# A change to a kernel

A Trainium2 kernel in Tile for eight cores. Each change is traced through the code before it is run; then its result is given, and at the end why.

## The inputs

From the reference program:

~~~python
kernel_name = 'mk_seq_postln_d1_jaxref_r4_d93ed7'
~~~

The reference program's inputs, by name, type and shape, before any split over the cores:

~~~text
L0_attn_x: bfloat16 [2, 2048, 256]
L0_attn_w_dw: bfloat16 [256, 3]
L0_attn_w_pw: bfloat16 [256, 256]
L0_attn_w_qkv: bfloat16 [768, 256]
L0_attn_w_o: bfloat16 [256, 256]
L0_attn_w_gate: bfloat16 [256, 256]
L0_attn_b_gate: bfloat16 [256]
L0_attn_ln_g: bfloat16 [256]
L0_attn_ln_b: bfloat16 [256]
L0_attn_w_moe_gate: bfloat16 [4, 256]
L0_attn_w1: bfloat16 [4, 1024, 256]
L0_attn_b1: bfloat16 [4, 1024]
L0_attn_w2: bfloat16 [4, 256, 1024]
L0_attn_b2: bfloat16 [4, 256]
L0_ffn_W_router: bfloat16 [256, 8]
L0_ffn_b_router: bfloat16 [8]
L0_ffn_W1: bfloat16 [8, 256, 1024]
L0_ffn_b1: bfloat16 [8, 1024]
L0_ffn_W2: bfloat16 [8, 1024, 256]
L0_ffn_b2: bfloat16 [8, 256]
~~~

## The kernel

This version passes the check below. Parts that the changes do not touch are left out, as marked.

~~~python
import numpy as np
import ml_dtypes
import concourse.bass as bass
from concourse import mybir
from concourse.libnrt import PhysicalAddress, logical_to_physical_core_id
from concourse.kernels.custom_comms.operand import get_peer_info
BF = mybir.dt.bfloat16
F32 = mybir.dt.float32
I32 = mybir.dt.int32
U32 = mybir.dt.uint32
ACT = mybir.ActivationFunctionType
ALU = mybir.AluOpType
AX = mybir.AxisListType
ENGT = mybir.EngineType
NOSYNC = mybir.DependencyInfo(mybir.DependencyClass.NoSync, mybir.DependencyReason.DATA)
ALL8 = [list(range(8))]
NPBF = ml_dtypes.bfloat16
T = 512
NB = 4
D = 256
HB = 2
HT = 256
def input_shard_spec():
    return {
        "L0_attn_w1": (("core_a", "core_b"), "hbm", None),
        "L0_attn_w2": (("core_a", "core_b"), None, "hbm"),
    }
def _tables():
    inv = 1.0 / 10000.0 ** (np.arange(0, 16, 2, dtype=np.float64) / 16)
    pos = np.arange(2048, dtype=np.float64)
    th = pos[None, :] * inv[:, None]
    d = np.arange(128)
    i = (d % 16) // 2
# ... lines 34 to 42 left out
    bd = bd.reshape(128, 136)
    causal = (np.arange(128)[:, None] <= np.arange(128)[None, :]).astype(np.float32)
    ident = np.eye(128)
    z = np.zeros((128, 128))
    rot = np.zeros((128, 128))
    for q in range(64):
        rot[2 * q + 1, 2 * q] = -1.0
        rot[2 * q, 2 * q + 1] = 1.0
    id2 = np.concatenate([ident, rot], axis=1)
    con1 = np.concatenate(
        [np.tile(causal, (1, 4)), np.tile((causal - 1) * 1e30, (1, 4)), bd, bd], axis=1
    )
    con2 = np.concatenate(
        [
            z, ident, z,
            np.triu(np.ones((128, 128)), 1),
            np.ones((128, 128)),
            np.arange(1, 257)[None, :].repeat(128, 0),
            np.stack([np.arange(1, 129), np.zeros(128)], 1)[:, None, :].repeat(8, 1).reshape(128, 16),
            np.stack([np.arange(129, 257), np.zeros(128)], 1)[:, None, :].repeat(8, 1).reshape(128, 16),
        ],
        axis=1,
    )
    even = ((d // 16) % 2 == 0).astype(np.float32)
    conf = np.concatenate([ident, np.arange(8)[None, :].repeat(128, 0)], axis=1).astype(np.float32)
    pc = np.zeros((8, 128, 12), np.float32)
    for p in range(8):
        pc[p, :, 0] = 0.0 if p % 4 == 0 else 1.0
        pc[p, :, 1] = 1.0 - pc[p, :, 0]
        pc[p, :, 2] = even
        pc[p, :, 3] = 1 - even
        for r in range(8):
            pc[p, :, 4 + r] = 1.0 if (r // 4 == p // 4 and r < p) else 0.0
    return cs.astype(NPBF), id2.astype(NPBF), con1.astype(NPBF), con2.astype(NPBF), conf, pc
def _peer(arm, q):
    ph = logical_to_physical_core_id(arm.logical - arm.logical % 8 + q, arm.node_id_4)
    return PhysicalAddress.from_phys(ph, node_id=arm.node_id_4)
def _engines(src, dst):
    return bin(get_peer_info(src, dst).peer_dma_mask).count("1")
def kernel(tc, ins, outs):
    from contextlib import ExitStack
    with ExitStack() as es:
        _body(tc, ins, outs, es)
def _body(tc, ins, outs, es):
    nc = tc.nc
    V, S, G, PE = nc.vector, nc.scalar, nc.gpsimd, nc.tensor
# ... lines 89 to 94 left out
    pc_d = nc.inline_tensor(pc_np.reshape(8 * 128, 12), name="pc_tab")
    cp = es.enter_context(tc.sbuf_pool(name="cp", bufs=1))
    wk = es.enter_context(tc.sbuf_pool(name="wk", bufs=2))
    ps = es.enter_context(tc.psum_pool(name="ps", bufs=1))
    def ct(shape, dt, name, tag=None):
        return cp.tile(shape, dt, name=name, tag=tag or name)
    def wt(shape, dt, name, tag=None, bufs=2):
        return wk.tile(shape, dt, name=name, tag=tag or name, bufs=bufs)
    def pmm(shape, dt=F32):
        return ps.tile(shape, dt, name="mm", tag="mm", bufs=3)
    def ptr(shape, dt=BF):
        return ps.tile(shape, dt, name="tr", tag="tr", bufs=3)
    def pacc(shape, dt=F32):
        return ps.tile(shape, dt, name="acc", tag="acc", bufs=1)
    def pfa(shape, dt=F32):
        return ps.tile(shape, dt, name="fa", tag="fa", bufs=1)
    def behind(m, first):
        tc.add_manual_dep(m.ins, first.ins.name, NOSYNC, reason="first write of the bank")
    pid = nc.sync.partition_id()
    x = ins["L0_attn_x"].rearrange("b t d -> (b t) d")
# ... lines 115 to 160 left out
    br_b = ct([128, 8], BF, "br_b")
    nc.sync.dma_start(out=br_b[:], in_=ins["L0_ffn_b_router"].rearrange("(a d) -> a d", a=1).to_broadcast([128, 8]))
    ident = idt[:, 0:128]
    rot = idt[:, 128:256]
    cmask = con1[:, 0:512]
    negm = con1[:, 512:1024]
    bd2 = con1[:, 1024:1296]
    ones_r0 = con1[:, 0:128]
    id0 = con2[:, 0:384]
    tri = con2[:, 384:512]
    ones128 = con2[:, 512:640]
    iota1 = con2[:, 640:896]
    tokc = con2[:, 896:928].rearrange("p (a e two) -> p a e two", a=2, two=2)
    identf = conf[:, 0:128]
# ... lines 175 to 185 left out
    for _ in range(10):
        PE.matmul(wu[:], zbf[:, 0:128], zbf[:], start=True, stop=True)
    wdf = ct([128, 2, 3], F32, "wdf")
    V.tensor_copy(wdf[:], wdw[:])
    wpd = ct([128, 3, 2, D], BF, "wpd")
    tp = ptr([128, 2, 2, 128])
    for k in range(2):
        for b in range(2):
            PE.transpose(tp[:, k, b, :], wpn[:, b, k * 128 : k * 128 + 128], ident)
    for k in range(2):
        for j in range(3):
            src = tp[:, k].rearrange("p b t -> p (b t)")
            if (k * 3 + j) % 2 == 0:
                V.tensor_scalar(wpd[:, j, k, :], src, wdf[:, k, j : j + 1], None, ALU.mult)
            else:
                S.activation(wpd[:, j, k, :], src, ACT.Copy, scale=wdf[:, k, j : j + 1])
    wqT = ct([128, 2, 768], BF, "wqT", "wqT")
    wrT = ct([128, 2, 512], BF, "wrT")
    def qkw(which):
        lo = which * 2
        for mat, dst, eng in ((ident, wqT, V.tensor_copy), (rot, wrT, S.copy)):
            if which == 2 and mat is rot:
                continue
            tp = ptr([128, 2, 2, 128], F32)
            for k in range(2):
                for b in range(2):
                    PE.matmul(tp[:, k, b, :], wqn[:, lo + b, k * 128 : k * 128 + 128], mat, start=True, stop=True)
            eng(dst[:, :, lo * 128 : lo * 128 + 256], tp[:].rearrange("p k b t -> p k (b t)"))
# ... lines 214 to 238 left out
    W8a = ct([128, 8, 1024], BF, "W8a")
    W8b = ct([128, 8, 1024], BF, "W8b")
    def share(i):
        tp = ptr([128, 1024])
        if i == 0:
            for k in range(2):
                for fb in range(4):
                    PE.transpose(tp[:, k * 512 + fb * 128 : k * 512 + fb * 128 + 128], w1s[:, fb, k * 128 : k * 128 + 128], ident)
        else:
            for fb in range(4):
                for k in range(2):
                    PE.transpose(tp[:, fb * 256 + k * 128 : fb * 256 + k * 128 + 128], w2s[:, k, fb * 128 : fb * 128 + 128], ident)
        V.tensor_copy(wsh[:, i, 0:512], tp[:, 0:512])
        S.copy(wsh[:, i, 512:1024], tp[:, 512:1024])
    def share_send(i):
        dst = (W8a, W8b)[i]
        with tc.collective(replica_groups=ALL8, shared_outs=[dst[:]], sems=1) as cc:
            inc = cc.remote_dma_broadcast_einops(dst[:], wsh[:, i, :], remote_sem=cc.sems[0], repeat="R p f -> S p R f")
            cc.wait_inc(cc.sems[0], inc, acquire=[dst[:]])
# ... lines 258 to 291 left out
        p_ = pacc([128, D])
# ... lines 293 to 302 left out
    def state(n):
        p_ = pacc([128, 2, 136])
        for c in range(2):
            for b in range(n):
                PE.matmul(p_[:, c, :], kt[:, b, c * 128 : c * 128 + 128], va[:, b, c * 8 : c * 8 + 8, :].rearrange("p h m -> p (h m)"), start=(b == 0), stop=(b == n - 1))
        return p_
    p_ = state(NB)
# ... lines 310 to 324 left out
        p_ = state(j + 1)
# ... lines 326 to 334 left out
    vc = ct([128, 128], F32, "vc")
# ... lines 336 to 340 left out
    wr = ct([128, 2, 8], F32, "wr")
    V.tensor_copy(wr[:], wr_b[:])
    br = ct([128, 8], F32, "br")
# ... lines 344 to 348 left out
        p_ = pmm([128, D])
# ... lines 350 to 354 left out
    hT = ct([128, 2, T], BF, "hT", "xT")
    gw = ct([128, NB, 4], F32, "gw")
    acc = ct([128, NB, D], F32, "acc")
    gwp = ct([128, NB, 128], BF, "gwp")
    G.memset(gwp[:].rearrange("p b e -> p (b e)"), 0.0)
    def rstd(mv, n):
        rs = wt([128, n], F32, "brs%d" % n)
        V.tensor_scalar(rs[:], mv, 1e-5, None, ALU.add)
        G.tensor_tensor(rs[:], rs[:], nhalf[:, 0:n], ALU.pow)
        return rs
    def stats(mv, src):
        st = wt([128, 6], F32, "bst")
        V.bn_stats(st[:], src)
        V.bn_aggr(mv, st[:])
    A = {}
    def blk(b):
        return slice(b * 128, b * 128 + 128)
# ... lines 372 to 394 left out
    for c in range(2):
        V.tensor_tensor(
            sp[:, c * 136 : c * 136 + 136].rearrange("p (h m) -> p h m", m=17),
            bd2[:, 0:136].rearrange("p (h m) -> p h m", m=17),
            pre[:, c * 17 : c * 17 + 17].unsqueeze(1).to_broadcast([128, 8, 17]),
            ALU.mult,
        )
    w1f = ct([128, 16, 1024], BF, "w1f")
    w2f = ct([128, 64, D], BF, "w2f")
    V.tensor_copy(w1f[0:1, :, 0], W8b[0:1, 7, 0:16])
    V.tensor_copy(w2f[0:1, 0:64:8, 0], W8b[0:1, 6, 0:8])
    for e in range(8):
        nc.sync.dma_start(out=w1f[:, e * 2 : e * 2 + 2, :], in_=ins["L0_ffn_W1"][e].rearrange("(k p) f -> p k f", p=128))
        nc.sync.dma_start(out=w2f[:, e * 8 : e * 8 + 8, :], in_=ins["L0_ffn_W2"][e].rearrange("(b p) d -> p b d", p=128))
    def values(b):
        bs = blk(b)
        sT = A["sT", b]
        av = (pacc if b % 2 == 0 else pfa)([128, 272])
        first = PE.matmul(av[:], ident, zbf[:, 0:272], start=True, stop=False, skip_group_check=True)
        if b > 0:
            for c in range(2):
                PE.matmul(av[:, c * 136 : c * 136 + 136], qT[:, c, bs], sl[:, b - 1, c * 136 : c * 136 + 136], start=False, stop=False, skip_group_check=True)
        for i in range(4):
            for c in range(2):
                for j in range(2):
                    h = c * 8 + i * 2 + j
                    PE.matmul(av[:, h * 17 : h * 17 + 17], sT[:, i, (c * 2 + j) * 128 : (c * 2 + j) * 128 + 128], va[:, b, h, :], start=False, stop=False, skip_group_check=True)
        for c in range(2):
            PE.matmul(av[:, c * 136 : c * 136 + 136], qT[:, c, bs], sp[:, c * 136 : c * 136 + 136], start=False, stop=(c == 1), skip_group_check=True)
        avv = av[:].rearrange("p (h m) -> p h m", m=17)
        rd = wt([128, 16], F32, "rd")
        V.tensor_scalar(rd[:], avv[:, :, 16], 1e-6, None, ALU.add)
        V.reciprocal(rd[:], rd[:])
        at = wt([128, 16, 16], BF, "at")
        V.tensor_tensor(at[:], avv[:, :, 0:16], rd[:].unsqueeze(2).to_broadcast([128, 16, 16]), ALU.mult)
        A["at", b] = at
    def output(b):
        at = A["at", b]
        tp = ptr([128, 2, 128])
        for k in range(2):
            PE.transpose(tp[:, k, :], at[:].rearrange("p h m -> p (h m)")[:, k * 128 : k * 128 + 128], ident)
        aT = wt([128, 2, 128], BF, "aT")
        S.copy(aT[:], tp[:])
        po = pmm([128, 2, D])
        for k in range(2):
            PE.matmul(po[:, 0, :], aT[:, k, :], woT[:, k, :], start=(k == 0), stop=(k == 1), skip_group_check=True)
        for k in range(2):
            PE.matmul(po[:, 1, k * 128 : k * 128 + 128], x1T[:, k, 1 + b * 128 : 129 + b * 128], ident, start=True, stop=True, skip_group_check=True)
        go = wt([128, D], F32, "go", "rpz")
        V.scalar_tensor_tensor(go[:], gate[:, b, :], 1.0, po[:, 0, :], ALU.add, ALU.mult)
        V.tensor_tensor(x2[:, b, :], go[:], po[:, 1, :], ALU.add)
        if b % 2 == 0:
            A["mv", b // 2] = wt([128, 2, 2], F32, "bmv")
        stats(A["mv", b // 2][:, b % 2, :], x2[:, b, :])
    def hidden(hf):
        mv = A["mv", hf]
        rs = rstd(mv[:, :, 1], 2)
        nb = wt([128, 2], F32, "nb")
        V.scalar_tensor_tensor(nb[:], mv[:, :, 0], -1.0, rs[:], ALU.mult, ALU.mult)
        for i in range(2):
            b = hf * HB + i
            bs = blk(b)
            xh = wt([128, D], BF, "xh")
            if i == 0:
                S.activation(xh[:], x2[:, b, :], ACT.Identity, bias=nb[:, i : i + 1], scale=rs[:, i : i + 1])
            else:
                V.tensor_scalar(xh[:], x2[:, b, :], rs[:, i : i + 1], nb[:, i : i + 1], ALU.mult, ALU.add)
            tp = ptr([128, 2, 128])
            for k in range(2):
                PE.transpose(tp[:, k, :], xh[:, k * 128 : k * 128 + 128], ident)
            V.tensor_scalar(hT[:, 0, bs], tp[:, 0, :], vc[:, 112:113], vc[:, 114:115], ALU.mult, ALU.add)
            S.activation(hT[:, 1, bs], tp[:, 1, :], ACT.Identity, bias=vc[:, 115:116], scale=vc[:, 113:114])
    def gating(hf):
        b0 = hf * HB
        bb = slice(b0, b0 + 2)
        lp = ptr([128, 2, 4], F32)
        for i in range(2):
            for k in range(2):
                PE.matmul(lp[:, i, :], hT[:, k, (b0 + i) * 128 : (b0 + i) * 128 + 128], wmg[:, k, :], start=(k == 0), stop=(k == 1))
        mx = wt([128, 2], F32, "mx")
        V.tensor_reduce(mx[:], lp[:], AX.X, ALU.max)
        lg = wt([128, 2, 4], F32, "lg")
        V.tensor_tensor(lg[:], lp[:], mx[:].unsqueeze(2).to_broadcast([128, 2, 4]), ALU.subtract)
        th = wt([128, 2, 4], F32, "th")
        S.activation(th[:], lg[:], ACT.Tanh, scale=0.5)
        de = wt([128, 2, 4], F32, "de")
        V.tensor_scalar(de[:], th[:], -1.0, 1.0, ALU.mult, ALU.add)
        V.reciprocal(de[:], de[:])
        ex = wt([128, 2, 4], F32, "ex")
        V.scalar_tensor_tensor(ex[:], th[:], 1.0, de[:], ALU.add, ALU.mult)
        sm = wt([128, 2], F32, "sm")
        V.tensor_reduce(sm[:], ex[:], AX.X, ALU.add)
        V.reciprocal(sm[:], sm[:])
        V.tensor_tensor(gw[:, bb, :], ex[:], sm[:].unsqueeze(2).to_broadcast([128, 2, 4]), ALU.mult)
        V.tensor_copy(gwp[:, bb, 0:4], gw[:, bb, :])
        tp = ptr([128, 2, 128])
        for i in range(2):
            PE.transpose(tp[:, i, :], gwp[:, b0 + i, :], ident)
        gT = wt([128, 2, 128], BF, "gT")
        S.copy(gT[:], tp[:])
        p_ = pmm([128, 2, D])
        for i in range(2):
            PE.matmul(p_[:, i, :], gT[:, i, :], b2a[:], start=True, stop=False)
            PE.matmul(p_[:, i, :], ident, x_tok[:, b0 + i, :], start=False, stop=True)
        for i in range(2):
            V.tensor_tensor(acc[:, b0 + i, :], p_[:, i, :], x2[:, b0 + i, :], ALU.add)
    hids = {}
    def moe1(hf, e):
        t0 = hf * HT
        hid = wt([128, 8, HT], BF, "hid", "st4", 4)
        for fp in range(4):
            p_ = pmm([128, 2, HT])
            for u in range(2):
                fb = fp * 2 + u
                R, fi = 2 * e + fb // 4, fb % 4
                for k in range(2):
                    PE.matmul(p_[:, u, :], W8a[:, R, k * 512 + fi * 128 : k * 512 + fi * 128 + 128], hT[:, k, t0 : t0 + HT], start=(k == 0), stop=(k == 1))
                S.activation(hid[:, fb, :], p_[:, u, :], ACT.Silu, bias=vc[:, e * 8 + fb : e * 8 + fb + 1])
        hids[hf, e] = hid
    def moe2(hf, e):
        hid = hids.pop((hf, e))
        y = pacc([128, 2, D])
        for i in range(2):
            b = hf * HB + i
            for fb in range(8):
                R, fi = 2 * e + fb // 4, fb % 4
                PE.matmul(y[:, i, :], hid[:, fb, i * 128 : i * 128 + 128], W8b[:, R, fi * 256 : fi * 256 + 256], start=(fb == 0), stop=(fb == 7))
            V.scalar_tensor_tensor(acc[:, b, :], y[:, i, :], gw[:, b, e : e + 1], acc[:, b, :], ALU.mult, ALU.add)
    x3 = ct([128, NB, D], F32, "x3", "kTm")
    x3b = ct([128, NB, D], BF, "x3b", "qT")
    wgt = ct([128, NB, 8], F32, "wgt")
    mine = ct([128, NB, D], BF, "mine", "kt")
    ENG = {"P": (PE, ENGT.PE), "A": (S, ENGT.Activation), "V": (V, ENGT.DVE)}
    yTs = ct([128, 3, 2, HT], BF, "yTs", "wqT")
    G.memset(yTs[:].rearrange("p i a b -> p (i a b)"), 0.0)
    TW = ct([128, 2, 2, 8, 2], BF, "TW")
    for hf in range(2):
        G.tensor_copy(TW[:, hf], tokc)
    regs = {}
    for key, (eng, _) in ENG.items():
# ... lines 535 to 538 left out
        st = eng.alloc_register("st" + key)
        eng.reg_mov(st, 256 if key == "A" else 128)
        regs[key] = (one, two, st)
    def normed(hf, dst):
        b0 = hf * HB
        mv = wt([128, 2, 2], F32, "bmv2")
        for i in range(2):
            stats(mv[:, i, :], acc[:, b0 + i, :])
        rs = rstd(mv[:, :, 1], 2)
        for i in range(2):
            V.tensor_scalar(dst[:, b0 + i, :], acc[:, b0 + i, :], mv[:, i, 0:1], rs[:, i : i + 1], ALU.subtract, ALU.mult)
    def route(hf):
        b0 = hf * HB
        normed(hf, x3)
        m8 = wt([128, 2, 8], F32, "m8")
        i8 = wt([128, 2, 8], U32, "i8")
        for i in range(2):
            b = b0 + i
            G.tensor_copy(x3b[:, b, :], x3[:, b, :])
            tpf = ptr([128, 2, 128], F32)
            for k in range(2):
                PE.transpose(tpf[:, k, :], x3[:, b, k * 128 : k * 128 + 128], identf)
            x3Tf = wt([128, 2, 128], F32, "x3Tf", "rpt")
            S.copy(x3Tf[:], tpf[:])
            lp = ptr([128, 8], F32)
            for k in range(2):
                PE.matmul(lp[:], x3Tf[:, k, :], wr[:, k, :], start=(k == 0), stop=(k == 1))
            lo = wt([128, 8], F32, "lo")
            V.tensor_tensor(lo[:], lp[:], br[:], ALU.add)
            V.max(m8[:, i, :], lo[:])
            V.max_index(i8[:, i, :], m8[:, i, :], lo[:])
        i8f = wt([128, 2, 2], F32, "i8f")
        V.tensor_copy(i8f[:], i8[:, :, 0:2])
        df = wt([128, 2], F32, "df")
        V.tensor_tensor(df[:], m8[:, :, 1], m8[:, :, 0], ALU.subtract)
        tt = wt([128, 2], F32, "tt")
        S.activation(tt[:], df[:], ACT.Tanh, scale=0.5)
        ww = wt([128, 2, 2], F32, "ww")
        V.tensor_scalar(ww[:, :, 1], tt[:], 0.5, 0.5, ALU.mult, ALU.add)
        V.tensor_scalar(ww[:, :, 0], tt[:], -0.5, 0.5, ALU.mult, ALU.add)
        wa = wt([128, 2, 2, 8], F32, "wa")
        for i in range(2):
            for j in range(2):
                V.tensor_scalar(wa[:, j, i, :], iota8, i8f[:, i, j : j + 1], ww[:, i, j : j + 1], ALU.is_equal, ALU.mult)
        V.tensor_tensor(wgt[:, b0 : b0 + 2, :], wa[:, 0], wa[:, 1], ALU.add)
        M = wt([128, 2, 8], BF, "M")
        V.tensor_scalar(M[:], wgt[:, b0 : b0 + 2, :], 0.0, None, ALU.is_gt)
        cn = ptr([128, 8], F32)
        for i in range(2):
            PE.matmul(cn[:], ones128, M[:, i, :], start=(i == 0), stop=(i == 1))
        rk = ptr([128, 2, 8], F32)
        PE.matmul(rk[:].rearrange("p a e -> p (a e)"), tri, M[:].rearrange("p a e -> p (a e)"), start=True, stop=False, skip_group_check=True)
        PE.matmul(rk[:, 1, :], ones128, M[:, 0, :], start=False, stop=True, skip_group_check=True)
        cnt = wt([1, 16], I32, "cnt")
        V.tensor_scalar(cnt[:, 0:8], cn[0:1, :], 1.0, None, ALU.max)
        ov = wt([1, 8], F32, "ov")
        V.tensor_scalar(ov[:], cn[0:1, :], 128.0, 127.0, ALU.is_gt, ALU.mult)
        V.tensor_scalar(cnt[:, 8:16], ov[:], 1.0, None, ALU.add)
        r1 = wt([128, 2, 8], F32, "r1")
        V.scalar_tensor_tensor(r1[:], rk[:], 1.0, M[:], ALU.add, ALU.mult)
        V.tensor_copy(TW[:, hf, :, :, 1], wgt[:, b0 : b0 + 2, :])
        sh = {}
        for key, (eng, et) in ENG.items():
            one, two, st = regs[key]
            _, v = nc.values_load_multi_w_load_instructions(cnt[0:1, 0:16], engines=(et,), min_val=1, max_val=256, skip_runtime_bounds_check_because="counts of 256 tokens, at least one")
            r0 = hf * 16
            for g in range(0, 8, 4):
                eng.move_shape([eng.shape_register(r0 + g + i) for i in range(4)], [[(one, v[g + i]), (one, one), (one, one), (one, one)] for i in range(4)])
                w = v[0:8] if key == "A" else v[8:16]
                eng.move_shape([eng.shape_register(r0 + 8 + g + i) for i in range(4)], [[(one, w[g + i]), (st, two), (one, one), (one, one)] for i in range(4)])
            sh[key] = [(eng.shape_register(r0 + e), eng.shape_register(r0 + 8 + e)) for e in range(8)]
        tw = wt([128, 2, 8, 2], F32, "tw")
        return {"r1": r1, "sh": sh, "tw": tw, "hf": hf}
    def gather(q, e):
        hf, sh, r1 = q["hf"], q["sh"], q["r1"]
        b0 = hf * HB
        P = wt([128, 2, HT], BF, "P", "rp0", 4)
        for tb in range(2):
            V.tensor_scalar(P[:, tb, :], iota1, r1[:, tb, e : e + 1], None, ALU.is_equal)
        xp = ptr([128, 2, HT], F32)
        for k in range(2):
            for tb in range(2):
                PE.matmul(xp[:, k, :].shape_from_register(sh["P"][e][0]), x3b[:, b0 + tb, k * 128 : k * 128 + 128], P[:, tb, :].shape_from_register(sh["P"][e][0]), start=(tb == 0), stop=(tb == 1))
        xe = wt([128, 2, HT], BF, "xe", "rp1", 3)
        S.activation(xe[:].shape_from_register(sh["A"][e][1]), xp[:].shape_from_register(sh["A"][e][1]), ACT.Copy)
        twp = ptr([128, 2, 2], F32)
        for sb in range(2):
            for tb in range(2):
                PE.matmul(twp[:, sb, :], P[:, tb, sb * 128 : sb * 128 + 128], TW[:, hf, tb, e, :], start=(tb == 0), stop=(tb == 1))
        V.tensor_copy(q["tw"][:, :, e, :], twp[:])
        q["xe", e] = xe
    def up(q, e):
        hf, sh, tw, xe = q["hf"], q["sh"], q["tw"], q["xe", e]
        n1 = {k: sh[k][e][0] for k in sh}
        hid = wt([128, 8, HT], BF, "hid", "st4", 4)
        for fp in range(4):
            p_ = pmm([128, 2, HT])
            for u in range(2):
                fb = fp * 2 + u
                for k in range(2):
                    PE.matmul(p_[:, u, :].shape_from_register(n1["P"]), w1f[:, e * 2 + k, fb * 128 : fb * 128 + 128], xe[:, k, :].shape_from_register(n1["P"]), start=(k == 0), stop=(k == 1))
                bias = vc[:, 32 + e * 8 + fb : 33 + e * 8 + fb]
                if u == 0:
                    S.activation(hid[:, fb, :].shape_from_register(n1["A"]), p_[:, u, :].shape_from_register(n1["A"]), ACT.Relu, bias=bias)
                else:
                    V.tensor_scalar(hid[:, fb, :].shape_from_register(n1["V"]), p_[:, u, :].shape_from_register(n1["V"]), bias, 0.0, ALU.add, ALU.max)
        PT = wt([128, HT], BF, "PT", None, 4)
        V.tensor_scalar(PT[:], iota1, tw[:, 0, e, 0:1], tw[:, 0, e, 1:2], ALU.is_equal, ALU.mult)
        PT2 = wt([128, HT], BF, "PT2", None, 4)
        G.tensor_scalar(PT2[:], iota1, tw[:, 1, e, 0:1], tw[:, 1, e, 1:2], ALU.is_equal, ALU.mult)
        q["up", e] = (hid, PT, PT2)
    def down(q, e):
        sh = q["sh"]
        hid = q["up", e][0]
        n1 = {k: sh[k][e][0] for k in sh}
        yT = yTs[:, e % 3]
        yp = pacc([128, 2, HT])
        for k in range(2):
            for fb in range(8):
                PE.matmul(yp[:, k, :].shape_from_register(n1["P"]), w2f[:, e * 8 + fb, k * 128 : k * 128 + 128], hid[:, fb, :].shape_from_register(n1["P"]), start=(fb == 0), stop=(fb == 7))
            bias = vc[:, 96 + e * 2 + k : 97 + e * 2 + k]
            if k == 0:
                S.activation(yT[:, k, :].shape_from_register(n1["A"]), yp[:, k, :].shape_from_register(n1["A"]), ACT.Identity, bias=bias)
            else:
                V.tensor_scalar(yT[:, k, :].shape_from_register(n1["V"]), yp[:, k, :].shape_from_register(n1["V"]), bias, None, ALU.add)
    def comb(q, e):
        sh = q["sh"]
        n2 = {k: sh[k][e][1] for k in sh}
        _, PT, PT2 = q["up", e]
        yT = yTs[:, e % 3]
        if e == 0:
            q["fa"] = pfa([128, 2, D])
            PE.matmul(q["fa"][:].rearrange("p a d -> p (a d)"), zbf[:, 0:128], zbf[:], start=True, stop=False, skip_group_check=True)
        fa = q["fa"]
        ys = ptr([128, 2, 2, 128], F32)
        for k in range(2):
            PE.matmul(ys[:, 0, k, :], yT[:, k, 0:128], ident, start=True, stop=True)
        for k in range(2):
            PE.matmul(ys[:, 1].shape_from_register(n2["P"]), yT[:, k, 128:256], id0[:, 128 - 128 * k : 384 - 128 * k].rearrange("p (a s) -> p a s", a=2).shape_from_register(n2["P"]), start=(k == 0), stop=(k == 1))
        yb = wt([128, 2, 2, 128], BF, "yb", "rpm")
        S.copy(yb[:, 0], ys[:, 0])
        V.tensor_copy(yb[:, 1].shape_from_register(n2["V"]), ys[:, 1].shape_from_register(n2["V"]))
        for tb in range(2):
            PE.matmul(fa[:, tb, :], PT[:, tb * 128 : tb * 128 + 128], yb[:, 0].rearrange("p a s -> p (a s)"), start=False, stop=False, skip_group_check=True)
            PE.matmul(fa[:, tb, :].rearrange("p (a s) -> p a s", a=2).shape_from_register(n2["P"]), PT2[:, tb * 128 : tb * 128 + 128], yb[:, 1].shape_from_register(n2["P"]), start=False, stop=(e == 7), skip_group_check=True)
    allo = W8a[:].rearrange("p r (b d) -> p r b d", b=NB)
    orow = outs[0].rearrange("b (r c p) d -> p (b r) c d", r=4, c=NB, p=128)
    def finish(q):
        hf, fa = q["hf"], q["fa"]
        b0 = hf * HB
        bb = slice(b0, b0 + 2)
        for tb in range(2):
            V.tensor_tensor(acc[:, b0 + tb, :], fa[:, tb, :], x3[:, b0 + tb, :], ALU.add)
        normed(hf, mine)
        G.tensor_copy(allo[:, 0, bb], mine[:, bb])
        with tc.collective(replica_groups=ALL8, shared_outs=[allo[:, :, bb]], sems=1, alternate_barrier_sems=(hf == 1)) as cc:
            for arm in tc.SwitchCoreId([ENGT.Pool], n=256):
                r = arm.logical % 8
                if r != 0:
                    me = get_peer_info(arm.pa, _peer(arm, 0))
                    cc.remote_dma(allo[:, r, bb], mine[:, bb], remote_sem=cc.sems[0], pid=me.peer_pid, routing_id=me.peer_routing_id, dma_engine_mask=me.peer_dma_mask)
                else:
                    cc.wait_entry_barrier(synchronizes=[allo[:, :, bb]])
                    cc.wait_inc(cc.sems[0], sum(_engines(_peer(arm, q_), arm.pa) for q_ in range(1, 8)), acquire=[allo[:, :, bb]])
        for c in range(b0, b0 + 2):
            nc.sync.dma_start(out=orow[:, :, c, :], in_=allo[:, :, c])
    values(0)
    values(1)
    output(0)
    output(1)
    values(2)
    hidden(0)
    values(3)
    output(2)
    moe1(0, 0)
    output(3)
    gating(0)
    hidden(1)
    Q = {}
    stages = [lambda i: gather(Q[i // 8], i % 8), lambda i: up(Q[i // 8], i % 8), lambda i: down(Q[i // 8], i % 8), lambda i: comb(Q[i // 8], i % 8)]
    lag = [2, 1, 0, -1]
    def step(i):
        for f, d in zip(stages, lag):
            if 0 <= i + d < 16:
                f(i + d)
    for e in range(1, 4):
        moe1(0, e)
        if e == 1:
            gating(1)
        moe2(0, e - 1)
    moe1(1, 0)
    moe2(0, 3)
    Q[0] = route(0)
    moe1(1, 1)
    moe2(1, 0)
    step(-2)
    moe1(1, 2)
    moe2(1, 1)
    step(-1)
    moe1(1, 3)
    moe2(1, 2)
    step(0)
    moe2(1, 3)
    Q[1] = route(1)
    for i in range(1, 17):
        step(i)
        if i == 8:
            finish(Q[0])
    finish(Q[1])
~~~

## The check

Each version is built for the chip and then run in the instruction-level simulator with its race detector on. The run must end, and the outputs must be finite and agree with the reference within bounds. A version can fail by a data race, a semaphore race, a deadlock, NaN or inf, wrong values, a read of memory that it has not written, or a refusal by the build. The simulator fills memory that was never written with NaN and refuses most reads of bytes that still belong to an earlier tile. Tile gives a tile its slot at its first write; tiles of one tag take their slots in the order in which the code first writes them, while other ready work may be reordered; a deadlock over slots is found when the kernel is built.

## Change 1, to the kernel above

~~~diff
--- before.py
+++ after.py
@@ -103,9 +103,9 @@
     def pmm(shape, dt=F32):
         return ps.tile(shape, dt, name="mm", tag="mm", bufs=3)
     def ptr(shape, dt=BF):
-        return ps.tile(shape, dt, name="tr", tag="tr", bufs=3)
+        return ps.tile(shape, dt, name="tr", tag="tr", bufs=2)
     def pacc(shape, dt=F32):
-        return ps.tile(shape, dt, name="acc", tag="acc", bufs=1)
+        return ps.tile(shape, dt, name="acc", tag="acc", bufs=2)
     def pfa(shape, dt=F32):
         return ps.tile(shape, dt, name="fa", tag="fa", bufs=1)
     def behind(m, first):
@@ -498,27 +498,31 @@
             PE.matmul(p_[:, i, :], ident, x_tok[:, b0 + i, :], start=False, stop=True)
         for i in range(2):
             V.tensor_tensor(acc[:, b0 + i, :], p_[:, i, :], x2[:, b0 + i, :], ALU.add)
-    hids = {}
-    def moe1(hf, e):
+    H = {}
+    def moe_up(m, c):
+        hf, e = divmod(m, 4)
         t0 = hf * HT
-        hid = wt([128, 8, HT], BF, "hid", "st4", 4)
-        for fp in range(4):
-            p_ = pmm([128, 2, HT])
-            for u in range(2):
-                fb = fp * 2 + u
-                R, fi = 2 * e + fb // 4, fb % 4
-                for k in range(2):
-                    PE.matmul(p_[:, u, :], W8a[:, R, k * 512 + fi * 128 : k * 512 + fi * 128 + 128], hT[:, k, t0 : t0 + HT], start=(k == 0), stop=(k == 1))
-                S.activation(hid[:, fb, :], p_[:, u, :], ACT.Silu, bias=vc[:, e * 8 + fb : e * 8 + fb + 1])
-        hids[hf, e] = hid
-    def moe2(hf, e):
-        hid = hids.pop((hf, e))
-        y = pacc([128, 2, D])
-        for i in range(2):
-            b = hf * HB + i
-            for fb in range(8):
-                R, fi = 2 * e + fb // 4, fb % 4
-                PE.matmul(y[:, i, :], hid[:, fb, i * 128 : i * 128 + 128], W8b[:, R, fi * 256 : fi * 256 + 256], start=(fb == 0), stop=(fb == 7))
+        if c == 0:
+            H[m] = wt([128, 8, HT], BF, "hid", "st4", 4)
+        hid = H[m]
+        p_ = pmm([128, 2, HT])
+        for u in range(2):
+            fb = c * 2 + u
+            R, fi = 2 * e + fb // 4, fb % 4
+            for k in range(2):
+                PE.matmul(p_[:, u, :], W8a[:, R, k * 512 + fi * 128 : k * 512 + fi * 128 + 128], hT[:, k, t0 : t0 + HT], start=(k == 0), stop=(k == 1))
+            S.activation(hid[:, fb, :], p_[:, u, :], ACT.Silu, bias=vc[:, e * 8 + fb : e * 8 + fb + 1])
+    def moe_down(m, c):
+        hf, e = divmod(m, 4)
+        if c == 0:
+            H["y", m] = pacc([128, 2, D])
+        hid, y = H[m], H["y", m]
+        i = c // 2
+        b = hf * HB + i
+        for fb in range(c % 2 * 4, c % 2 * 4 + 4):
+            R, fi = 2 * e + fb // 4, fb % 4
+            PE.matmul(y[:, i, :], hid[:, fb, i * 128 : i * 128 + 128], W8b[:, R, fi * 256 : fi * 256 + 256], start=(fb == 0), stop=(fb == 7))
+        if c % 2 == 1:
             V.scalar_tensor_tensor(acc[:, b, :], y[:, i, :], gw[:, b, e : e + 1], acc[:, b, :], ALU.mult, ALU.add)
     x3 = ct([128, NB, D], F32, "x3", "kTm")
     x3b = ct([128, NB, D], BF, "x3b", "qT")
@@ -544,35 +548,47 @@
         mv = wt([128, 2, 2], F32, "bmv2")
         for i in range(2):
             stats(mv[:, i, :], acc[:, b0 + i, :])
+            yield
         rs = rstd(mv[:, :, 1], 2)
+        yield
+        yield
         for i in range(2):
             V.tensor_scalar(dst[:, b0 + i, :], acc[:, b0 + i, :], mv[:, i, 0:1], rs[:, i : i + 1], ALU.subtract, ALU.mult)
-    def route(hf):
+        yield
+    def route(hf, q):
         b0 = hf * HB
-        normed(hf, x3)
+        yield from normed(hf, x3)
         m8 = wt([128, 2, 8], F32, "m8")
         i8 = wt([128, 2, 8], U32, "i8")
+        x3Tf = [wt([128, 2, 128], F32, "x3Tf", "rpt") for _ in range(2)]
         for i in range(2):
             b = b0 + i
             G.tensor_copy(x3b[:, b, :], x3[:, b, :])
             tpf = ptr([128, 2, 128], F32)
             for k in range(2):
                 PE.transpose(tpf[:, k, :], x3[:, b, k * 128 : k * 128 + 128], identf)
-            x3Tf = wt([128, 2, 128], F32, "x3Tf", "rpt")
-            S.copy(x3Tf[:], tpf[:])
-            lp = ptr([128, 8], F32)
-            for k in range(2):
-                PE.matmul(lp[:], x3Tf[:, k, :], wr[:, k, :], start=(k == 0), stop=(k == 1))
-            lo = wt([128, 8], F32, "lo")
-            V.tensor_tensor(lo[:], lp[:], br[:], ALU.add)
-            V.max(m8[:, i, :], lo[:])
-            V.max_index(i8[:, i, :], m8[:, i, :], lo[:])
+            yield
+            S.copy(x3Tf[i][:], tpf[:])
+        lp = ptr([128, 2, 8], F32)
+        for i in range(2):
+            yield
+            for k in range(2):
+                PE.matmul(lp[:, i, :], x3Tf[i][:, k, :], wr[:, k, :], start=(k == 0), stop=(k == 1))
+        yield
+        lo = wt([128, 2, 8], F32, "lo")
+        V.tensor_tensor(lo[:], lp[:], br[:].unsqueeze(1).to_broadcast([128, 2, 8]), ALU.add)
+        for i in range(2):
+            V.max(m8[:, i, :], lo[:, i, :])
+        df = wt([128, 2], F32, "df")
+        V.tensor_tensor(df[:], m8[:, :, 1], m8[:, :, 0], ALU.subtract)
+        for i in range(2):
+            V.max_index(i8[:, i, :], m8[:, i, :], lo[:, i, :])
         i8f = wt([128, 2, 2], F32, "i8f")
         V.tensor_copy(i8f[:], i8[:, :, 0:2])
-        df = wt([128, 2], F32, "df")
-        V.tensor_tensor(df[:], m8[:, :, 1], m8[:, :, 0], ALU.subtract)
+        yield
         tt = wt([128, 2], F32, "tt")
         S.activation(tt[:], df[:], ACT.Tanh, scale=0.5)
+        yield
         ww = wt([128, 2, 2], F32, "ww")
         V.tensor_scalar(ww[:, :, 1], tt[:], 0.5, 0.5, ALU.mult, ALU.add)
         V.tensor_scalar(ww[:, :, 0], tt[:], -0.5, 0.5, ALU.mult, ALU.add)
@@ -583,20 +599,25 @@
         V.tensor_tensor(wgt[:, b0 : b0 + 2, :], wa[:, 0], wa[:, 1], ALU.add)
         M = wt([128, 2, 8], BF, "M")
         V.tensor_scalar(M[:], wgt[:, b0 : b0 + 2, :], 0.0, None, ALU.is_gt)
-        cn = ptr([128, 8], F32)
-        for i in range(2):
-            PE.matmul(cn[:], ones128, M[:, i, :], start=(i == 0), stop=(i == 1))
-        rk = ptr([128, 2, 8], F32)
-        PE.matmul(rk[:].rearrange("p a e -> p (a e)"), tri, M[:].rearrange("p a e -> p (a e)"), start=True, stop=False, skip_group_check=True)
-        PE.matmul(rk[:, 1, :], ones128, M[:, 0, :], start=False, stop=True, skip_group_check=True)
+        V.tensor_copy(TW[:, hf, :, :, 1], wgt[:, b0 : b0 + 2, :])
+        yield
+        yield
+        cr = ptr([128, 3, 8], F32)
+        first = PE.matmul(cr[:, 0:2, :].rearrange("p a e -> p (a e)"), tri, M[:].rearrange("p a e -> p (a e)"), start=True, stop=False, skip_group_check=True)
+        behind(PE.matmul(cr[:, 1, :], ones128, M[:, 0, :], start=False, stop=False, skip_group_check=True), first)
+        for i in range(2):
+            behind(PE.matmul(cr[:, 2, :], ones128, M[:, i, :], start=False, stop=(i == 1), skip_group_check=True), first)
+        yield
         cnt = wt([1, 16], I32, "cnt")
-        V.tensor_scalar(cnt[:, 0:8], cn[0:1, :], 1.0, None, ALU.max)
+        V.tensor_scalar(cnt[:, 0:8], cr[0:1, 2, :], 1.0, None, ALU.max)
         ov = wt([1, 8], F32, "ov")
-        V.tensor_scalar(ov[:], cn[0:1, :], 128.0, 127.0, ALU.is_gt, ALU.mult)
+        V.tensor_scalar(ov[:], cr[0:1, 2, :], 128.0, 127.0, ALU.is_gt, ALU.mult)
         V.tensor_scalar(cnt[:, 8:16], ov[:], 1.0, None, ALU.add)
         r1 = wt([128, 2, 8], F32, "r1")
-        V.scalar_tensor_tensor(r1[:], rk[:], 1.0, M[:], ALU.add, ALU.mult)
-        V.tensor_copy(TW[:, hf, :, :, 1], wgt[:, b0 : b0 + 2, :])
+        V.scalar_tensor_tensor(r1[:], cr[:, 0:2, :], 1.0, M[:], ALU.add, ALU.mult)
+        q["r1"] = r1
+        yield
+        yield
         sh = {}
         for key, (eng, et) in ENG.items():
             one, two, st = regs[key]
@@ -607,89 +628,122 @@
                 w = v[0:8] if key == "A" else v[8:16]
                 eng.move_shape([eng.shape_register(r0 + 8 + g + i) for i in range(4)], [[(one, w[g + i]), (st, two), (one, one), (one, one)] for i in range(4)])
             sh[key] = [(eng.shape_register(r0 + e), eng.shape_register(r0 + 8 + e)) for e in range(8)]
-        tw = wt([128, 2, 8, 2], F32, "tw")
-        return {"r1": r1, "sh": sh, "tw": tw, "hf": hf}
-    def gather(q, e):
-        hf, sh, r1 = q["hf"], q["sh"], q["r1"]
-        b0 = hf * HB
+        q.update(sh=sh, hf=hf)
+        yield
+    def onehot(i):
+        q, e = Q[i // 8], i % 8
         P = wt([128, 2, HT], BF, "P", "rp0", 4)
         for tb in range(2):
-            V.tensor_scalar(P[:, tb, :], iota1, r1[:, tb, e : e + 1], None, ALU.is_equal)
+            V.tensor_scalar(P[:, tb, :], iota1, q["r1"][:, tb, e : e + 1], None, ALU.is_equal)
+        q["P", e] = P
+    def gather_x(i):
+        q, e = Q[i // 8], i % 8
+        n1 = q["sh"]["P"][e][0]
+        b0, P = q["hf"] * HB, q["P", e]
         xp = ptr([128, 2, HT], F32)
         for k in range(2):
             for tb in range(2):
-                PE.matmul(xp[:, k, :].shape_from_register(sh["P"][e][0]), x3b[:, b0 + tb, k * 128 : k * 128 + 128], P[:, tb, :].shape_from_register(sh["P"][e][0]), start=(tb == 0), stop=(tb == 1))
+                PE.matmul(xp[:, k, :].shape_from_register(n1), x3b[:, b0 + tb, k * 128 : k * 128 + 128], P[:, tb, :].shape_from_register(n1), start=(tb == 0), stop=(tb == 1))
         xe = wt([128, 2, HT], BF, "xe", "rp1", 3)
-        S.activation(xe[:].shape_from_register(sh["A"][e][1]), xp[:].shape_from_register(sh["A"][e][1]), ACT.Copy)
+        n2 = q["sh"]["A"][e][1]
+        S.activation(xe[:].shape_from_register(n2), xp[:].shape_from_register(n2), ACT.Copy)
+        q["xe", e] = xe
+    def gather_t(i):
+        q, e = Q[i // 8], i % 8
+        P = q["P", e]
         twp = ptr([128, 2, 2], F32)
         for sb in range(2):
             for tb in range(2):
-                PE.matmul(twp[:, sb, :], P[:, tb, sb * 128 : sb * 128 + 128], TW[:, hf, tb, e, :], start=(tb == 0), stop=(tb == 1))
-        V.tensor_copy(q["tw"][:, :, e, :], twp[:])
-        q["xe", e] = xe
-    def up(q, e):
-        hf, sh, tw, xe = q["hf"], q["sh"], q["tw"], q["xe", e]
+                PE.matmul(twp[:, sb, :], P[:, tb, sb * 128 : sb * 128 + 128], TW[:, q["hf"], tb, e, :], start=(tb == 0), stop=(tb == 1))
+        tw = wt([128, 2, 2], F32, "tw", None, 3)
+        q["tw", e] = (tw, twp)
+    def scatter(i):
+        q, e = Q[i // 8], i % 8
+        tw, twp = q["tw", e]
+        V.tensor_copy(tw[:], twp[:])
+        PT = wt([128, HT], BF, "PT", None, 4)
+        V.tensor_scalar(PT[:], iota1, tw[:, 0, 0:1], tw[:, 0, 1:2], ALU.is_equal, ALU.mult)
+        PT2 = wt([128, HT], BF, "PT2", None, 4)
+        G.tensor_scalar(PT2[:], iota1, tw[:, 1, 0:1], tw[:, 1, 1:2], ALU.is_equal, ALU.mult)
+        q["PT", e] = (PT, PT2)
+    def up(i, c):
+        q, e = Q[i // 8], i % 8
+        sh = q["sh"]
+        xe = q["xe", e]
         n1 = {k: sh[k][e][0] for k in sh}
-        hid = wt([128, 8, HT], BF, "hid", "st4", 4)
-        for fp in range(4):
-            p_ = pmm([128, 2, HT])
-            for u in range(2):
-                fb = fp * 2 + u
-                for k in range(2):
-                    PE.matmul(p_[:, u, :].shape_from_register(n1["P"]), w1f[:, e * 2 + k, fb * 128 : fb * 128 + 128], xe[:, k, :].shape_from_register(n1["P"]), start=(k == 0), stop=(k == 1))
-                bias = vc[:, 32 + e * 8 + fb : 33 + e * 8 + fb]
-                if u == 0:
-                    S.activation(hid[:, fb, :].shape_from_register(n1["A"]), p_[:, u, :].shape_from_register(n1["A"]), ACT.Relu, bias=bias)
-                else:
-                    V.tensor_scalar(hid[:, fb, :].shape_from_register(n1["V"]), p_[:, u, :].shape_from_register(n1["V"]), bias, 0.0, ALU.add, ALU.max)
-        PT = wt([128, HT], BF, "PT", None, 4)
-        V.tensor_scalar(PT[:], iota1, tw[:, 0, e, 0:1], tw[:, 0, e, 1:2], ALU.is_equal, ALU.mult)
-        PT2 = wt([128, HT], BF, "PT2", None, 4)
-        G.tensor_scalar(PT2[:], iota1, tw[:, 1, e, 0:1], tw[:, 1, e, 1:2], ALU.is_equal, ALU.mult)
-        q["up", e] = (hid, PT, PT2)
-    def down(q, e):
+        if c == 0:
+            q["hid", e] = wt([128, 8, HT], BF, "hid", "st4", 4)
+        hid = q["hid", e]
+        p_ = pmm([128, 2, HT])
+        for u in range(2):
+            fb = c * 2 + u
+            for k in range(2):
+                PE.matmul(p_[:, u, :].shape_from_register(n1["P"]), w1f[:, e * 2 + k, fb * 128 : fb * 128 + 128], xe[:, k, :].shape_from_register(n1["P"]), start=(k == 0), stop=(k == 1))
+            bias = vc[:, 32 + e * 8 + fb : 33 + e * 8 + fb]
+            if u == 0:
+                S.activation(hid[:, fb, :].shape_from_register(n1["A"]), p_[:, u, :].shape_from_register(n1["A"]), ACT.Relu, bias=bias)
+            else:
+                V.tensor_scalar(hid[:, fb, :].shape_from_register(n1["V"]), p_[:, u, :].shape_from_register(n1["V"]), bias, 0.0, ALU.add, ALU.max)
+    def down(i, c):
+        q, e = Q[i // 8], i % 8
         sh = q["sh"]
-        hid = q["up", e][0]
+        hid = q["hid", e]
         n1 = {k: sh[k][e][0] for k in sh}
         yT = yTs[:, e % 3]
-        yp = pacc([128, 2, HT])
-        for k in range(2):
-            for fb in range(8):
-                PE.matmul(yp[:, k, :].shape_from_register(n1["P"]), w2f[:, e * 8 + fb, k * 128 : k * 128 + 128], hid[:, fb, :].shape_from_register(n1["P"]), start=(fb == 0), stop=(fb == 7))
+        if c == 0:
+            q["yp", e] = pacc([128, 2, HT])
+        yp = q["yp", e]
+        k = c // 2
+        for fb in range(c % 2 * 4, c % 2 * 4 + 4):
+            PE.matmul(yp[:, k, :].shape_from_register(n1["P"]), w2f[:, e * 8 + fb, k * 128 : k * 128 + 128], hid[:, fb, :].shape_from_register(n1["P"]), start=(fb == 0), stop=(fb == 7))
+        if c % 2 == 1:
             bias = vc[:, 96 + e * 2 + k : 97 + e * 2 + k]
             if k == 0:
                 S.activation(yT[:, k, :].shape_from_register(n1["A"]), yp[:, k, :].shape_from_register(n1["A"]), ACT.Identity, bias=bias)
             else:
                 V.tensor_scalar(yT[:, k, :].shape_from_register(n1["V"]), yp[:, k, :].shape_from_register(n1["V"]), bias, None, ALU.add)
-    def comb(q, e):
-        sh = q["sh"]
-        n2 = {k: sh[k][e][1] for k in sh}
-        _, PT, PT2 = q["up", e]
+    def turn(i):
+        q, e = Q[i // 8], i % 8
+        n2 = q["sh"]["P"][e][1]
         yT = yTs[:, e % 3]
+        ys = ptr([128, 2, 2, 128], F32)
+        for k in range(2):
+            PE.matmul(ys[:, 0, k, :], yT[:, k, 0:128], ident, start=True, stop=True)
+        for k in range(2):
+            PE.matmul(ys[:, 1].shape_from_register(n2), yT[:, k, 128:256], id0[:, 128 - 128 * k : 384 - 128 * k].rearrange("p (a s) -> p a s", a=2).shape_from_register(n2), start=(k == 0), stop=(k == 1))
+        q["ys", e] = ys
+    def turned(i):
+        q, e = Q[i // 8], i % 8
+        n2 = q["sh"]["V"][e][1]
+        ys = q["ys", e]
+        yb = wt([128, 2, 2, 128], BF, "yb", "rpm", 2)
+        S.copy(yb[:, 0], ys[:, 0])
+        V.tensor_copy(yb[:, 1].shape_from_register(n2), ys[:, 1].shape_from_register(n2))
+        q["yb", e] = yb
+    def comb(i):
+        q, e = Q[i // 8], i % 8
+        n2 = q["sh"]["P"][e][1]
+        PT, PT2 = q["PT", e]
+        yb = q["yb", e]
         if e == 0:
             q["fa"] = pfa([128, 2, D])
             PE.matmul(q["fa"][:].rearrange("p a d -> p (a d)"), zbf[:, 0:128], zbf[:], start=True, stop=False, skip_group_check=True)
         fa = q["fa"]
-        ys = ptr([128, 2, 2, 128], F32)
-        for k in range(2):
-            PE.matmul(ys[:, 0, k, :], yT[:, k, 0:128], ident, start=True, stop=True)
-        for k in range(2):
-            PE.matmul(ys[:, 1].shape_from_register(n2["P"]), yT[:, k, 128:256], id0[:, 128 - 128 * k : 384 - 128 * k].rearrange("p (a s) -> p a s", a=2).shape_from_register(n2["P"]), start=(k == 0), stop=(k == 1))
-        yb = wt([128, 2, 2, 128], BF, "yb", "rpm")
-        S.copy(yb[:, 0], ys[:, 0])
-        V.tensor_copy(yb[:, 1].shape_from_register(n2["V"]), ys[:, 1].shape_from_register(n2["V"]))
         for tb in range(2):
             PE.matmul(fa[:, tb, :], PT[:, tb * 128 : tb * 128 + 128], yb[:, 0].rearrange("p a s -> p (a s)"), start=False, stop=False, skip_group_check=True)
-            PE.matmul(fa[:, tb, :].rearrange("p (a s) -> p a s", a=2).shape_from_register(n2["P"]), PT2[:, tb * 128 : tb * 128 + 128], yb[:, 1].shape_from_register(n2["P"]), start=False, stop=(e == 7), skip_group_check=True)
+            PE.matmul(fa[:, tb, :].rearrange("p (a s) -> p a s", a=2).shape_from_register(n2), PT2[:, tb * 128 : tb * 128 + 128], yb[:, 1].shape_from_register(n2), start=False, stop=(e == 7), skip_group_check=True)
     allo = W8a[:].rearrange("p r (b d) -> p r b d", b=NB)
     orow = outs[0].rearrange("b (r c p) d -> p (b r) c d", r=4, c=NB, p=128)
     def finish(q):
         hf, fa = q["hf"], q["fa"]
         b0 = hf * HB
-        bb = slice(b0, b0 + 2)
         for tb in range(2):
             V.tensor_tensor(acc[:, b0 + tb, :], fa[:, tb, :], x3[:, b0 + tb, :], ALU.add)
-        normed(hf, mine)
+            yield
+        yield from normed(hf, mine)
+    def deliver(hf):
+        b0 = hf * HB
+        bb = slice(b0, b0 + 2)
         G.tensor_copy(allo[:, 0, bb], mine[:, bb])
         with tc.collective(replica_groups=ALL8, shared_outs=[allo[:, :, bb]], sems=1, alternate_barrier_sems=(hf == 1)) as cc:
             for arm in tc.SwitchCoreId([ENGT.Pool], n=256):
@@ -710,38 +764,53 @@
     hidden(0)
     values(3)
     output(2)
-    moe1(0, 0)
     output(3)
     gating(0)
     hidden(1)
-    Q = {}
-    stages = [lambda i: gather(Q[i // 8], i % 8), lambda i: up(Q[i // 8], i % 8), lambda i: down(Q[i // 8], i % 8), lambda i: comb(Q[i // 8], i % 8)]
-    lag = [2, 1, 0, -1]
-    def step(i):
-        for f, d in zip(stages, lag):
-            if 0 <= i + d < 16:
-                f(i + d)
-    for e in range(1, 4):
-        moe1(0, e)
-        if e == 1:
-            gating(1)
-        moe2(0, e - 1)
-    moe1(1, 0)
-    moe2(0, 3)
-    Q[0] = route(0)
-    moe1(1, 1)
-    moe2(1, 0)
-    step(-2)
-    moe1(1, 2)
-    moe2(1, 1)
-    step(-1)
-    moe1(1, 3)
-    moe2(1, 2)
-    step(0)
-    moe2(1, 3)
-    Q[1] = route(1)
-    for i in range(1, 17):
-        step(i)
-        if i == 8:
-            finish(Q[0])
-    finish(Q[1])
+    gating(1)
+    Q = {0: {}, 1: {}}
+    side = []
+    def slot(n=1):
+        for _ in range(n):
+            if side and next(side[0], side) is side:
+                side.pop(0)
+    def drain():
+        while side:
+            slot()
+    def at(f, i, *a):
+        if 0 <= i < 16:
+            f(i, *a)
+    with tc.manual_schedule(engines={ENGT.PE, ENGT.Activation, ENGT.DVE}):
+        for m in range(-1, 8):
+            if m == 4:
+                side.append(route(0, Q[0]))
+            for c in range(4):
+                if m + 1 < 8:
+                    moe_up(m + 1, c)
+                if m >= 0:
+                    moe_down(m, c)
+                slot(2)
+        drain()
+        side.append(route(1, Q[1]))
+        onehot(0)
+        onehot(1)
+        for i in range(-3, 19):
+            at(scatter, i + 1)
+            at(turned, i - 2)
+            if i >= -2:
+                at(onehot, i + 4)
+            for c in range(4):
+                at(up, i + 1, c)
+                at(down, i, c)
+                slot()
+            at(gather_x, i + 3)
+            at(gather_t, i + 3)
+            at(comb, i - 3)
+            at(turn, i - 1)
+            slot()
+            if i == 10:
+                side.append(finish(Q[0]))
+        side.append(finish(Q[1]))
+        drain()
+    deliver(0)
+    deliver(1)
~~~

### Trace

1. Hunks in order.
- `ptr`: tag "tr" goes from 3 to 2 banks. `pacc`: tag "acc" goes from 1 to 2.
- `moe1`/`moe2` become `moe_up`/`moe_down`, in four chunks each; tags "st4", "mm", "acc".
- `normed` and `route` become generators. `lp` and `lo` cover both blocks. `cn` and `rk` merge into one bank `cr` with `behind` edges. `r1` and `sh` go into `q`.
- `gather` splits into `onehot` ("rp0", 4), `gather_x` ("tr", "rp1"), `gather_t` ("tr", "tw" 3) and `scatter` ("PT" 4, "PT2" 4).
- `up` and `down` are chunked; `comb` splits into `turn` ("tr"), `turned` ("rpm") and `comb` ("fa").
- `finish` is a generator; the collective moves to `deliver`.
- The driver becomes a loop inside `tc.manual_schedule(engines={ENGT.PE, ENGT.Activation, ENGT.DVE})`, with new lags.

2. PSUM space. mm 3 + tr 2 + acc 2 + fa 1 = 8 banks, and the Trainium skill's PSUM page gives 8 per partition. The largest new tile, `[128, 2, HT]` F32, is 2048 bytes, exactly one bank. The sum closes. SBUF growth is tiny: `tw` shrinks from 128 to 16 bytes per buffer and `lo` grows to 64.

3. Merged bank `cr`. Does a later start clear earlier bits? Only `first` has `start=True`, over columns 0 to 15. The matmul on `cr[:, 1, :]` then accumulates, and the first on `cr[:, 2, :]` finds clear bits and overwrites, the second adds. The skill's PSUM page says `first_mm` clears the whole bank's bits and a clear bit means overwrite; `behind` keeps the others after `first`. Closed. In `lp[:, i, :]` the groups run one after another, and the second start leaves the first group's data intact. Closed.

4. Who writes `r1` and `sh` before use? `route(0, Q[0])` has about 18 yields; m = 4..7 gives 32 slots, then `drain()`. Both exist before `onehot(0)`. `route(1, Q[1])` gets five slots per trip from i = -3: `r1` is set in segment 16, at i = 0. `onehot(8)` comes at i = 4 and `gather_x(8)` at i = 5. Closed. `route(0)` starts at m = 4, after `moe_down(3, c)` finished blocks 0 and 1 of `acc`. Closed.

5. Bank "fa", one buffer. `comb(7)` runs at i = 10, then `finish(Q[0])` is appended. At i = 11 slots c = 0 and 1 read `fa`, and `comb(8)` writes a new one after the chunk loop of that trip. Closed.

6. Tag "tr" with two slots. `twp(j)` is written at i = j-3 and read by `scatter(j)` at i = j-1; `ys(j)` is written at i = j+1 and read at i = j+2. At the end of trip i, `twp(i+2)`, `twp(i+3)` and `ys(i-1)` are all open in code order: three against two. Is that a cycle? The PE write of `ys(i-1)` waits for the `tensor_copy` of `scatter(i+2)`, the first vector instruction of trip i+1. That copy needs only `twp(i+2)`, already written, and a "tw" slot. Vector instructions before it need no PE work behind `turn(i-1)`. So the bank wait alone can be met.
The route(1) tiles also fit: `lp` is open while `xp(1)` is first written, but `twp(0)` is freed by `scatter(0)`, and `twp(1)` reuses the bank of `xp(1)` once ScalarE has read it. `cr` at the end of i = -1 waits for `scatter(1)`, which does not depend on it. No cycle of this tag by itself.

7. Tag "PT", four slots: `PT = wt([128, HT], BF, "PT", None, 4)`. `at(scatter, i + 1)` writes PT(j) at i = j-1. `at(comb, i - 3)` reads PT(j) at i = j+3, after the chunk loop. Old code had `up` at lag +1 and `comb` at lag -1, so a tile lived for two steps; now it lives for four.
Allocations: PT(0) at i = -1, PT(1) at 0, PT(2) at 1, PT(3) at 2. All four slots are taken. At i = 3, `scatter(4)` writes PT(4), the fifth. The oldest, PT(0), is read last by `comb(0)`, at i = 3, near the end of the trip. Thus the vector instruction `V.tensor_scalar(PT[:], iota1, ...)` of `scatter(4)` waits for PE to finish `comb(0)`.

8. Can PE reach `comb(0)` without the vector engine passing `scatter(4)`? At i = 3 PE has, in order, `up(4, c)` and `down(3, c)` for c = 0..3, then `gather_x(6)`, `gather_t(6)`, `comb(0)`.
Each `up(4, c)` takes one "mm" bank of three. Its u = 1 half is emptied by `V.tensor_scalar(hid[:, fb, :]..., bias, 0.0, ALU.add, ALU.max)`, which lies behind `scatter(4)` and `turned(1)` on the vector engine. Banks from `up(3, ...)` were freed in trip 2, so c = 0, 1 and 2 get their banks. `up(4, 3)` needs a fourth, i.e. the bank of `up(4, 0)`, whose vector evacuation is behind the blocked PT(4) write.
So PE stops at `up(4, 3)`, ahead of `comb(0)`; the vector engine stops at PT(4), waiting for `comb(0)`. Each waits for the other.

9. Might reordering break the cycle? All three of PE, ScalarE and VectorE are named in `tc.manual_schedule`, and the code hand-interleaves them, so the vector evacuation cannot be moved ahead of `scatter(4)`, nor `comb(0)` ahead of `up(4, 3)`. The skill also has VectorE's queue as strict FIFO and matmuls in program order, so the hardware does not rescue it. Token counts do not matter: the slots are static.

10. Remaining places. PT2 has the same lifetime of four trips, but it is written on GpSimd, which is not in the ordered set; its fifth write merely waits. `yTs[:, e % 3]`: `down(j)` writes at i = j, `turn(j)` reads at i = j+1; distance three suffices. "rpm" with two: `turned(j)` at i = j+2, `comb(j)` at j+3; fits. "rp0" with four: P lives two trips; fits. "rp1" with three: xe(j) is written at i = j-3 and last read by `up(j)` at j-1; at the end of trip i, xe(i+2) and xe(i+3) are open; fits. "tw" with three: written and read inside `scatter`; fits. "st4" with four: hid(j) is open in trips j-1 and j; fits. Parts of the setup are left out and do not bear on this.

11. Weighing. Space, PSUM bits, producers and the "tr" banks close. The "PT" ring is one short: five lifetimes overlap at trip i = 3 against four slots, and the three "mm" banks keep PE from reaching the releasing read. The cycle is independent of timing and data, and slot cycles are found when the kernel is built. The forecast is a deadlock.

Verdict before the run: it deadlocks (chance of passing: 4 in 100).

### Result

The version deadlocked.

~~~text
concourse.bass_interp.DeadlockException: Deadlock detected!
Tile PT2_1994 (needed by I-1995, InstTensorScalarPtr from kernel.py::667) is waiting for a slot of tag 'PT2' (without tag= or offset=, a tile's tag is its name) of pool 'wk' (bufs=4); all of that tag's slots are held by PT2_1577, PT2_1656, PT2_1843, PT2_1917.
Tile PT_1992 (needed by I-1993, InstTensorScalarPtr from kernel.py::665) is waiting for a slot of tag 'PT' (without tag= or offset=, a tile's tag is its name) of pool 'wk' (bufs=4); all of that tag's slots are held by PT_1575, PT_1654, PT_1841, PT_1915.
Tile mm_2038 (needed by I-2039, InstMatmult from kernel.py::681) is waiting for a slot of tag 'mm' (without tag= or offset=, a tile's tag is its name) of pool 'ps' (bufs=3); all of that tag's slots are held by mm_2003, mm_2015, mm_2027.
If the tiles on a line above must be live at the same time, raise bufs= for their tag or give some of them another tag.
Core 0, ins I-1998, InstTensorCopy from kernel.py::721 deadlocked waiting for instruction I-1993, InstTensorScalarPtr from kernel.py::665 to start in instruction I-1998
Core 0, ins I-2000, InstTensorScalarPtr from kernel.py::637 deadlocked waiting for instruction I-1998, InstTensorCopy from kernel.py::721 to start in instruction I-2000
Core 0, ins I-2001, InstTensorScalarPtr from kernel.py::637 deadlocked waiting for instruction I-2000, InstTensorScalarPtr from kernel.py::637 to start in instruction I-2001
Core 0, ins I-2009, InstTensorScalarPtr from kernel.py::686 deadlocked waiting for instruction I-2001, InstTensorScalarPtr from kernel.py::637 to start in instruction I-2009
Core 0, ins I-2021, InstTensorScalarPtr from kernel.py::686 deadlocked waiting for instruction I-2009, InstTensorScalarPtr from kernel.py::686 to start in instruction I-2021
Core 0, ins I-2033, InstTensorScalarPtr from kernel.py::686 deadlocked waiting for instruction I-2021, InstTensorScalarPtr from kernel.py::686 to start in instruction I-2033
[cut]
~~~

## Trying a fix

Steps 7 and 8 found it: PT_1992 is the fifth "PT" tile, mm_2038 the fourth "mm" bank. PT2_1994 shares that lifetime. The message is cut. Repair: five buffers for both tags, since later waits target the preceding trip's `comb`; lags and banks stay.

~~~diff
--- before.py
+++ after.py
@@ -662,7 +662,7 @@
         tw, twp = q["tw", e]
         V.tensor_copy(tw[:], twp[:])
-        PT = wt([128, HT], BF, "PT", None, 4)
+        PT = wt([128, HT], BF, "PT", None, 5)
         V.tensor_scalar(PT[:], iota1, tw[:, 0, 0:1], tw[:, 0, 1:2], ALU.is_equal, ALU.mult)
-        PT2 = wt([128, HT], BF, "PT2", None, 4)
+        PT2 = wt([128, HT], BF, "PT2", None, 5)
         G.tensor_scalar(PT2[:], iota1, tw[:, 1, 0:1], tw[:, 1, 1:2], ALU.is_equal, ALU.mult)
         q["PT", e] = (PT, PT2)
~~~

At trip i, `scatter(i + 1)` now needs the buffer released by `comb(i - 4)`, which PE reaches at the end of trip i - 1, before `turn(i - 2)` and the next `up`. The "tr", "tw", "rp1" and "acc" waits also point backwards. The added buffers cost 1024 bytes per partition in SBUF; left-out allocations make that total uncertain. A value fault or race hidden behind the deadlock is the other risk, but a pass is likelier. Chance of passing: 80 in 100.

The patched version passed the check.

The run confirms that five buffers per tag remove the deadlock and that SBUF holds them; it was not run on a chip. The patch cures the fault for the check, at 1024 bytes per partition, and leaves the lags and the code order as they are. The `PT2` hunk was not tested alone.

Two wordings need correcting. "the fourth "mm" bank": there are three banks, and that tile is the trip's fourth. "The "tr" [...] waits also point backwards": `ys(i-1)` waits for `scatter(i+2)`, in the next trip.

## Why change 1 failed

Once all slots of a tag are held, Tile gives the next tile a slot only when an earlier tile of that tag is released, and under a fixed engine order that release must not lie behind the waiting write. Before the change `up` wrote `PT` at j-1 and `comb` read it at j+1, so four slots sufficed. With five, the release lies at the end of the trip before the write, ahead of any work that needs VectorE to pass it.

On a chip. The build stops while the instructions are being ordered, so no program exists and nothing reaches a chip.

The trace in hindsight. The forecast of a deadlock was right. Steps 7 and 8 decide it, and both hold. One detail of step 10 is false, without bearing on the verdict: the distance for `yTs[:, e % 3]` is not always three. As e is `i % 8`, `down(6)` and `down(8)` share a slot at distance two, which still suffices because `turn(6)` reads at i = 7.

Step 9 rested on a guess about what `tc.manual_schedule` fixes. The printed VectorE chain bears it out for that engine; PE's order is likely, its lines being cut. The failing run left the closed doubt about "fa" untested. The patched version keeps the same two "tr" banks and one "fa" bank and passes. Step 10's remark on `PT2` fits the message, where it appears as a waiter.

To carry over. When a software pipeline's lags are changed under a fixed engine order, count for each tag the trips from a tile's first write to its last read, against `bufs`. Where the write that reuses a slot comes before the releasing read in the code, check whether the reading engine can get to that read without work queued behind the write.
